# A change to a kernel

A Trainium2 kernel in raw Bass. Each change is traced through the code before it is run; then its result is given, and at the end why.

## The inputs

From the reference program:

~~~python
kernel_name = 'mk_sandwich_d1_jaxref_r4_856e08'
~~~

The reference program's inputs, by name, type and shape:

~~~text
L0_attn_hidden_states: float32 [4, 1024, 512]
L0_attn_W_in: float32 [512, 2048]
L0_attn_b_in: float32 [2048]
L0_attn_conv_w: float32 [4, 1024]
L0_attn_conv_b: float32 [1024]
L0_attn_W_x: float32 [1024, 160]
L0_attn_W_dt: float32 [128, 1024]
L0_attn_b_dt: float32 [1024]
L0_attn_W_out: float32 [1024, 512]
L0_attn_b_out: float32 [512]
L0_attn_a_log: float32 [1024, 16]
L0_attn_d_param: float32 [1024]
L0_ffn_SU_ug: float32 [512]
L0_ffn_SU_dp: float32 [2048]
L0_ffn_Wscale_ug: float32 [4096]
L0_ffn_Wscale_dp: float32 [512]
L0_ffn_W_up: float32 [2048, 512]
L0_ffn_W_gate: float32 [2048, 512]
L0_ffn_W_down: float32 [512, 2048]
~~~

## The kernel

This version passes the check below. Parts that the changes do not touch are left out, as marked.

~~~python
import concourse.bass as bass
from concourse import mybir
from contextlib import ExitStack
F32 = mybir.dt.float32
F32R = mybir.dt.float32r
ALU = mybir.AluOpType
ACT = mybir.ActivationFunctionType
P = 128
DM, DI, NST, DTR, KC = 512, 1024, 16, 128, 4
FF = 2048
BATCH, SEQ = 4, 1024
TOK = BATCH * SEQ
EPS = 1e-5
BIG = 3.0e38
T = 256
TB = T // P
NCH = TOK // T
CPB = SEQ // T
KT = DM // P
DT = DI // P
HALO = KC - 1
def wait_first(eng, sem, value, passed):
    eng.wait_ge(sem, value)
    eng.sem_inc(passed, 1)
def mamba_block(nc, x, W, scratch_bc, x2):
    ctx = ExitStack()
    with ctx:
        def sb(name, shape, dt=F32):
            return ctx.enter_context(nc.sbuf_tensor(name, shape, dt))
        def pb(name, shape):
            return ctx.enter_context(nc.psum_tensor(name, shape, F32))
        def sem(name):
            return ctx.enter_context(nc.semaphore(name))
        w_in = sb("w_in", [P, KT, 2 * DI])
        w_x = sb("w_x", [P, DT, DTR + 2 * NST])
        w_dt = sb("w_dt", [P, DI])
        w_out = sb("w_out", [P, DT, DM])
        taps = sb("taps", [P, DT, KC])
        diag = sb("diag", [P, DT * KC, P])
        ident = sb("ident", [P, P])
# ... lines 41 to 44 left out
        b_out = sb("b_out", [1, DM])
        ones = sb("ones", [1, P])
        a_neg = sb("a_neg", [P, DT, NST])
        lim = sb("lim", [P, NCH + 1, 2])
        lim_now = sb("lim_now", [P, 2])
# ... lines 50 to 60 left out
        xnT = [sb(f"xnT{i}", [P, KT, T]) for i in range(2)]
        hid = sb("hid", [P, DT, HALO + T])
        soft_e = hid[:, :, 0:T]
        soft_w = sb("soft_w", [P, DT, T])
        conv = [sb(f"conv{i}", [P, DT, T]) for i in range(2)]
        delta = [sb(f"delta{i}", [P, DT, T]) for i in range(2)]
# ... lines 67 to 74 stand in the diff
        dbx = [sb(f"dbx{i}", [P, DT, T]) for i in range(2)]
# ... lines 76 to 81 stand in the diff
        pX = pb("pX", [P, 2, DM])
        loaded = sem("loaded"); setup_d = sem("setup_d"); setup_p = sem("setup_p"); setup_a = sem("setup_a")
        x_in = sem("x_in"); res_in = sem("res_in"); x2_stored = sem("x2_stored")
        stats_done = sem("stats_done"); mv_done = sem("mv_done"); veps_done = sem("veps_done")
        rstd_done = sem("rstd_done"); xn_done = sem("xn_done")
        halo_done = sem("halo_done"); lim_done = sem("lim_done")
        m_filled = sem("m_filled"); m_evac = sem("m_evac")
        conv_done = sem("conv_done"); gate_done = sem("gate_done")
        bc_stored = sem("bc_stored")
# ... lines 91 to 97 stand in the diff
        rstd2_done = sem("rstd2_done"); shift2_done = sem("shift2_done"); res_done = sem("res_done")
# ... lines 99 to 112 stand in the diff
                return i
# ... lines 114 to 119 stand in the diff
            iteration(0, 0, False, True)
            def pair(p):
                for j in range(2):
                    iteration(2 * p + (1 + j), (1 + j) % 2, True, True)
            return pair, lambda: (iteration(NCH - 1, (NCH - 1) % 2, True, False), epilogue())
        def run(eng, iteration, front0, epilogue):
            pair, finish = schedule(iteration, front0, epilogue)
            with eng.Fori(0, (NCH - 2) // 2) as p:
                pair(p)
            finish()
        @block.sync
        def _(sp):
            sp.dma_start(xb[:, :, :], x[0, :, :].rearrange("(a p) m -> p a m", p=P)).then_inc(x_in, 16)
            sp.dma_start(w_in[:, :, :], W["W_in"].rearrange("(k p) n -> p k n", p=P)).then_inc(loaded, 16)
            for dst, name in ((taps[:, :, :], "conv_w"), (b_in[:, :], "b_in"), (b_conv[:, :], "conv_b"),
                              (b_dt[:, :], "b_dt"), (d_skip[:, :], "d_param"), (a_neg[:, :, :], "a_log")):
                sp.dma_start(dst, W[name]).then_inc(loaded, 16)
            sp.dma_start(ident[:, :], W["ident"]).then_inc(loaded, 16)
            sp.dma_start(w_x[:, :, :], W["W_x"].rearrange("(k p) n -> p k n", p=P)).then_inc(loaded, 16)
            sp.dma_start(w_dt[:, :], W["W_dt"]).then_inc(loaded, 16)
            sp.dma_start(w_out[:, :, :], W["W_out"].rearrange("(k p) n -> p k n", p=P)).then_inc(loaded, 16)
            sp.dma_start(b_out[:, :], W["b_out"].rearrange("(a n) -> a n", a=1)).then_inc(loaded, 16)
            sp.dma_start(ones[:, :], W["ones"]).then_inc(loaded, 16)
            def b_rows(c, g):
# ... lines 144 to 159 stand in the diff
                        wait_first(sp, m_filled, KT, sp_passed)
                    elif not isinstance(c, int):
                        wait_first(sp, m_filled, unit(c - 1, O_XT + KT - 1) + 1, sp_passed)
                    sp.dma_start(xb[:, :, :], x[bass.ds(c + 1, 1), :, :].rearrange("q (a p) m -> p (q a) m", p=P)).then_inc(x_in, 16)
                if has_back:
                    if has_front:
                        wait_first(sp, m_filled, unit(c, O_XT + KT - 1) + 1, sp_passed)
                    sp.dma_start(xb[:, :, :], x[bass.ds(c - 1, 1), :, :].rearrange("q (a p) m -> p (q a) m", p=P)).then_inc(res_in, 16)
                def more_rows(groups):
# ... lines 169 to 182 stand in the diff
                sp.dma_start(x2[NCH - 1, :, :].rearrange("(a p) m -> p a m", p=P), xb[:, :, :]).then_inc(x2_stored, 16)
                wait_first(sp, x2_stored, 16 * NCH, sp_passed)
            run(sp, iteration, front0, epilogue)
        @block.tensor
        def _(pe):
            def take(i, number):
                if i % 2 == 0 and not (isinstance(number, int) and number < 4):
                    pe.wait_ge(m_evac, number - 2)
            def slot_of(i):
                return i % 4
            def xT(c, kt, par):
# ... lines 194 to 197 left out
                for tb in range(TB):
                    mm = pe.transpose(pM[:, slot_of(O_XT + kt), tb * P:(tb + 1) * P],
                                      xb[:, tb, kt * P:(kt + 1) * P], ident[:, :])
                mm.then_inc(m_filled, 1)
            def in_proj(c, i, column, src):
                take(i, unit(c, i))
                for kt in range(KT):
                    mm = pe.matmul(pM[:, slot_of(i), :], w_in[:, kt, column:column + P], src[:, kt, :],
                                   start=(kt == 0), stop=(kt == KT - 1))
                mm.then_inc(m_filled, 1)
            def hidden(c, dt, par):
                if dt == 0:
                    pe.wait_ge(m_evac, unit(c, O_XT + KT - 1) + 1)
                in_proj(c, O_HID + dt, dt * P, xnT[1 - par])
            def conv_taps(c, dt):
                if dt == 0:
                    pe.wait_ge(m_evac, unit(c, O_HID + DT - 1) + 1)
                take(O_CONV + dt, unit(c, O_CONV + dt))
                for k in range(KC):
                    mm = pe.matmul(pM[:, slot_of(O_CONV + dt), :], diag[:, dt * KC + k, :], hid[:, dt, k:k + T],
                                   start=(k == 0), stop=(k == KC - 1))
# ... lines 219 to 237 stand in the diff
                              start=True, stop=True).then_inc(m_filled, 1)
            def gates(c, dt, par, has_front):
                n = gate_unit(c, dt, has_front)
                take(dt, n)
                for kt in range(KT):
                    mm = pe.matmul(pM[:, slot_of(dt), :], w_in[:, kt, DI + dt * P:DI + (dt + 1) * P], xnT[par][:, kt, :],
                                   start=(kt == 0), stop=(kt == KT - 1))
                mm.then_inc(m_filled, 1)
            def turn_h(c, n):
# ... lines 247 to 253 stand in the diff
                        mm = pe.transpose(hT[i % 2][:, dt * P:(dt + 1) * P], h[n % 2][:, dt, tb * P:(tb + 1) * P], ident[:, :])
                    mm.then_inc(h_turned, 1)
            def turn_y(c):
                pe.wait_ge(acc_done, c * (NST * TB))
                for j in range(DT // 2):
                    if j >= 2:
                        pe.wait_ge(y_skip, (c - 1) * DT + 2 * (j - 1))
                    for a in range(2):
                        for tb in range(TB):
# ... lines 263 to 298 stand in the diff
                for kt in range(KT):
                    xT(-1, kt, 1)
                for dt in range(DT):
                    hidden(-1, dt, 1)
                pe.wait_ge(setup_d, DT * KC)
# ... lines 304 to 315 stand in the diff
            def full(i, number):
                act.wait_ge(m_filled, number + (2 if i % 2 == 0 else 1))
            def xT(c, par):
                for kt in range(KT):
                    full(kt, unit(c, O_XT + kt))
                    act.activation(xnT[1 - par][:, kt, :], pM[:, kt, :], ACT.Copy).then_inc(m_evac, 1)
            def hidden(c, dt, par):
                if dt == 0:
                    act.wait_ge(halo_done, c + 2)
                full(O_HID + dt, unit(c, O_HID + dt))
                act.activation(hid[:, dt, HALO:], pM[:, (O_HID + dt) % 4, :], ACT.Identity,
# ... lines 327 to 350 stand in the diff
                                   bias=b_dt[:, dt:dt + 1]).then_inc(m_evac, 1)
            def soft_exp(c, par):
                act.wait_ge(m_evac, unit(c, O_DT + DT - 1) + 1)
                act.activation(soft_e, delta[1 - par][:, :, :], ACT.Abs).then_inc(e_done, 1)
                act.wait_ge(e_done, 2 * (c + 1) + 1)
                act.activation(soft_e, soft_e, ACT.Exp, scale=-1.0).then_inc(e_done, 1)
# ... lines 357 to 404 stand in the diff
                xT(-1, 1)
                for dt in range(DT):
                    hidden(-1, dt, 1)
# ... lines 408 to 419 stand in the diff
                dve.wait_ge(x_in, 16 * (c + 2))
                for tb in range(TB):
                    dve.bn_stats(stats[:, tb, :], xb[:, tb, :]).then_inc(stats_done, 1)
                for tb in range(TB):
                    wait_first(dve, stats_done, TB * (c + 1) + tb + 1, dve_passed)
                    dve.bn_aggr(mv[:, tb, :], stats[:, tb, :]).then_inc(mv_done, 1)
# ... lines 426 to 439 left out
            def soft_q(c):
                dve.wait_ge(w_done, c + 2)
                dve.scalar_tensor_tensor(soft_e, soft_w[:, :, :], -1.0, soft_e, ALU.add, ALU.subtract).then_inc(q_done, 1)
            def soft_end(c, par):
                dve.wait_ge(ln_done, c + 2)
                dve.tensor_tensor(soft_w[:, :, :], soft_w[:, :, :], soft_e, ALU.subtract).then_inc(lq_done, 1)
                dve.wait_ge(lq_done, c + 2)
                dve.scalar_tensor_tensor(delta[1 - par][:, :, :], delta[1 - par][:, :, :], 0.0, soft_w[:, :, :],
                                         ALU.max, ALU.add).then_inc(delta_done, 1)
            def scans(c, n):
                dve.wait_ge(dbx_done, c * NST + n + 1)
# ... lines 451 to 460 stand in the diff
                    cn = bcT[par][:, tb, NST + n:NST + n + 1]
                    dve.wait_ge(h_turned, c * (NST * TB) + i + 1)
                    if n == 0:
                        if not (isinstance(c, int) and c == 0):
                            dve.wait_ge(y_turned, (DT // 2) * c)
                        dve.tensor_scalar(acc[:, tb, :], hT[i % 2][:, :], cn, None, ALU.mult).then_inc(acc_done, 1)
                    else:
                        dve.wait_ge(acc_done, c * (NST * TB) + i - TB + 1)
                        dve.scalar_tensor_tensor(acc[:, tb, :], hT[i % 2][:, :], cn, acc[:, tb, :],
                                                 ALU.mult, ALU.add).then_inc(acc_done, 1)
# ... lines 471 to 477 left out
            def out_stats(c, tb):
                dve.wait_ge(out_mm, TB * (c - 1) + tb + 1)
                dve.bn_stats(stats2[:, tb, :], pX[:, tb, :]).then_inc(st2_done, 1)
                wait_first(dve, st2_done, TB * (c - 1) + tb + 1, dve_passed)
                dve.bn_aggr(mv2[:, tb, :], stats2[:, tb, :]).then_inc(mv2_done, 1)
            def out_norm(c):
# ... lines 484 to 488 left out
                for tb in range(TB):
                    dve.wait_ge(shift2_done, TB * (c - 1) + tb + 1)
                    dve.tensor_scalar(xb[:, tb, :], xb[:, tb, :], shift2[:, tb:tb + 1], None, ALU.add).then_inc(res_done, 1)
                for tb in range(TB):
                    dve.wait_ge(res_done, TB * (c - 1) + tb + 1)
                    dve.scalar_tensor_tensor(xb[:, tb, :], pX[:, tb, :], rstd2[:, tb:tb + 1], xb[:, tb, :],
                                             ALU.mult, ALU.add).then_inc(z_done, 1)
            def iteration(c, par, has_back, has_front):
                for n in range(NST):
                    if n == 0 and has_front:
                        norm_stats(c)
                    scans(c, n)
# ... lines 501 to 506 stand in the diff
                    if n == 1 and has_back:
# ... lines 508 to 523 stand in the diff
                dve.wait_ge(loaded, 16 * NLOAD)
                for dt in range(DT):
                    for k in range(KC):
                        dve.tensor_scalar(diag[:, dt * KC + k, :], ident[:, :], taps[:, dt, k:k + 1], None,
                                          ALU.mult).then_inc(setup_d, 1)
                dve.wait_ge(setup_a, 1)
                dve.tensor_scalar(a_neg[:, :, :], a_neg[:, :, :], -1.0, None, ALU.mult).then_inc(setup_d, 1)
                soft_q(-1)
                soft_end(-1, 1)
            def epilogue():
                add_h(NCH - 1, NST - 1, (NCH - 1) % 2)
                skip(NCH, NCH % 2)
                for tb in range(TB):
                    out_stats(NCH, tb)
                out_norm(NCH)
            run(dve, iteration, front0, epilogue)
        @block.gpsimd
        def _(pool):
            def rsqrt(c, which):
                m, ve, r, sm, sv, sr = ((mv, veps, rstd, mv_done, veps_done, rstd_done),
                                        (mv2, veps2, rstd2, mv2_done, veps2_done, rstd2_done))[which]
                wait_first(pool, sm, TB * (c + 1), pool_passed)
                pool.tensor_scalar(ve[:, :], m[:, :, 1], EPS, 1.0, ALU.add, ALU.mult).then_inc(sv, 1)
                pool.wait_ge(sv, c + 1)
                pool.tensor_tensor(r[:, :], ve[:, :], half[:, :], ALU.pow).then_inc(sr, 1)
            def b_times_u(c, n, par):
                g = n // NBG
# ... lines 551 to 566 stand in the diff
                if not (isinstance(c, int) and c < 0):
                    pool.wait_ge(dbx_done, NST * (c + 1))
                pool.tensor_tensor(u[:, :, :], delta[1 - par][:, :, :], conv[1 - par][:, :, :], ALU.mult).then_inc(u_done, 1)
# ... lines 570 to 608 stand in the diff
            run(pool, iteration, front0, epilogue)
HT = FF // P
T2 = 512
TB2 = T2 // P
NCH2 = TOK // T2
HALVES = 2
FH = FF // HALVES
FT = FH // P
def hadamard_block(nc, W, scratch_w):
    ctx = ExitStack()
    with ctx:
        def sb(name, shape, dt=F32):
            return ctx.enter_context(nc.sbuf_tensor(name, shape, dt))
        def sem(name):
            return ctx.enter_context(nc.semaphore(name))
# ... lines 624 to 647 left out
        before = [sum(len(s) for _, s in JOBS[:j]) for j in range(len(JOBS) + 1)]
# ... lines 649 to 722 left out
        def _(act):
            act.wait_ge(su_done, 2)
            for i in range(len(JOBS) * TILES):
# ... lines 726 to 729 left out
                scale = su_ug[:, t // 4:t // 4 + 1] if j < 2 else su_dp[:, t:t + 1]
                act.activation(scaled[i % 2][:, :], ps[i % 4][:, :], ACT.Copy, scale=scale).then_inc(evac, 1)
def ffn_block(nc, x2, W, scratch_w, scratch_part, out):
    ctx = ExitStack()
    with ctx:
        def sb(name, shape, dt=F32):
            return ctx.enter_context(nc.sbuf_tensor(name, shape, dt))
        def pb(name):
            return ctx.enter_context(nc.psum_tensor(name, [P, T2], F32))
        def sem(name):
            return ctx.enter_context(nc.semaphore(name))
# ... lines 741 to 744 left out
        xT = [sb(f"xT_{s}", [P, KT, T2], F32R) for s in ("hi", "lo")]
# ... lines 746 to 750 left out
        ident = sb("ident2", [P, P])
# ... lines 752 to 769 left out
        sp_passed, dve_passed, pool_passed = (sem(f"f_{e}_passed") for e in ("sp", "dve", "pool"))
        o_normed = sem("o_normed"); o_done = sem("o_done"); out_stored = sem("out_stored")
        PIECES = 2 * KT + FT // 2
        def piece(half_no, q):
            if q < 2 * KT:
                kt, which = divmod(q, 2)
# ... lines 776 to 780 left out
        def run(eng, weights, first_front, step):
            for half_no in range(HALVES):
                weights(half_no)
                first_front(half_no * NCH2)
                step(half_no, 0, half_no * NCH2, True)
                with eng.Fori(1, NCH2 - 1) as ck:
                    step(half_no, ck, half_no * NCH2, True)
                step(half_no, NCH2 - 1, half_no * NCH2, False)
# ... lines 789 to 846 left out
        def _(pe):
            pe.wait_ge(small_in, 32)
            def front(step_no):
                pe.wait_ge(xn_done, TB2 * (step_no + 1))
                for kt in range(KT):
                    if kt >= 2:
                        pe.wait_ge(x_lo, KT * step_no + kt - 1)
                    for tb in range(TB2):
                        mm = pe.transpose(pT[kt % 2][:, tb * P:(tb + 1) * P], xs[:, tb, kt * P:(kt + 1) * P], ident[:, :])
                    mm.then_inc(xT_filled, 1)
            PASSES = ((0, 0), (0, 1), (1, 0))
            def step(half_no, ck, base, more):
                i = ck + base
                pe.wait_ge(x_lo, KT * (i + 1))
                for ft in range(FT):
                    for bank, which, freed, filled in ((pg, 1, silu_done, gate_mm), (pu, 0, p_done, up_mm)):
                        if ft >= 2:
                            pe.wait_ge(freed, FT * i + ft - 1)
                        for kt in range(KT):
                            for n, (a, b) in enumerate(PASSES):
                                lo = which * FH + ft * P
                                mm = pe.matmul(bank[ft % 2][:, :], wug[a][:, kt, lo:lo + P], xT[b][:, kt, :],
# ... lines 869 to 873 left out
                for tb in range(TB2):
# ... lines 875 to 878 left out
                    for ft in range(FT):
                        for n, (a, b) in enumerate(PASSES):
                            mm = pe.matmul(po[tb % 2][:, :], prod[a][:, ft, tb * P:(tb + 1) * P], wd[b][:, ft, :],
# ... lines 882 to 885 left out
        def _(act):
# ... lines 887 to 900 left out
            def step(half_no, ck, base, more):
                i = ck + base
                for ft in range(FT):
# ... lines 904 to 907 left out
                    act.activation(s_gate[ft % 2][:, :], pg[ft % 2][:, :], ACT.Silu,
                                   scale=scale_ug[:, HT + f:HT + f + 1]).then_inc(silu_done, 1)
# ... lines 910 to 993 left out
def kernel(**inputs):
# ... lines 995 to 998 left out
    arrays, W = {}, {}
    def give(name, a):
        a = np.ascontiguousarray(a)
        arrays[f"in_{name}"] = a
        W[name] = nc.dram_tensor(f"in_{name}", a.shape, mybir.dt.from_np(a.dtype), kind="ExternalInput").ap()
    by_partition = ("b_in", "conv_b", "b_dt", "d_param", "SU_ug", "SU_dp", "Wscale_ug")
    for name in _INS:
# ... lines 1006 to 1013 left out
        elif short in by_partition:
            a = a.reshape(-1, P).T
        give(short, a)
    give("ident", np.eye(P, dtype=np.float32))
    h = np.ones((1, 1), np.float32)
    while len(h) < P:
        h = np.block([[h, h], [h, -h]])
    give("h128", h)
    give("ones", np.ones((1, P), np.float32))
    out = nc.dram_tensor("out", (TOK, DM), F32, kind="ExternalOutput").ap()
    scratch_bc = nc.dram_tensor("scratch_bc", (NCH, 2 * NST, T), F32, kind="Internal").ap()
    x = W["hidden_states"].rearrange("b l m -> (b l) m").rearrange("(c t) m -> c t m", t=T)
    x2 = nc.dram_tensor("scratch_x2", (TOK, DM), F32, kind="Internal").ap()
    scratch_w = [nc.dram_tensor(f"scratch_w_{n}", shape, F32, kind="Internal").ap()
                 for n, shape in (("up", (DM, FF)), ("gate", (DM, FF)), ("down", (FF, DM)))]
    scratch_part = nc.dram_tensor("scratch_part", (NCH2, T2, DM), F32, kind="Internal").ap()
    hadamard_block(nc, W, scratch_w)
    mamba_block(nc, x, W, scratch_bc, x2.rearrange("(c t) m -> c t m", t=T))
    ffn_block(nc, x2.rearrange("(c t) m -> c t m", t=T2), W, scratch_w, scratch_part,
              out.rearrange("(c t) m -> c t m", t=T2))
    r = run_bass_kernel_spmd(nc, [arrays], core_ids=[0])
    return r.results[0]["out"].reshape(BATCH, SEQ, DM)
~~~

## The check

Each version is built for the chip and then run in the instruction-level simulator with its race detector on. The run must end, and the outputs must be finite and agree with the reference within bounds. A version can fail by a data race, a semaphore race, a deadlock, NaN or inf, wrong values, a read of memory that it has not written, or a refusal by the build. The simulator fills memory that was never written with NaN and refuses most reads of bytes that still belong to an earlier tile.

## Change 1, to the kernel above

~~~diff
--- before.py
+++ after.py
@@ -67,8 +67,8 @@
         gate = sb("gate", [P, DT, T])
         u = sb("u", [P, DT, T])
         dtin = soft_w[:, 0, :]
-        bc = soft_w[0:2 * NST, 1, :]
-        bcT = [sb(f"bcT{i}", [P, TB, 2 * NST]) for i in range(2)]
+        bc = soft_w[0:TB * 2 * NST, 1, 0:P]
+        bcT = [sb(f"bcT{i}", [P, P // (2 * NST), 2 * NST]) for i in range(2)]
         NBG = 2
         NG = NST // NBG
         bb = [sb(f"bb{i}", [P, NBG, T]) for i in range(2)]
@@ -76,6 +76,7 @@
         h = [sb(f"h{i}", [P, DT, T]) for i in range(2)]
         da = sb("da", [P, DT, T])
         carry = sb("carry", [P, NST, DT])
+        da0 = sb("da0", [P, NST, DT])
         acc = sb("acc", [P, TB, DI])
         hT = [pb(f"hT{i}", [P, DI]) for i in range(2)]
         pM = pb("pM", [P, 4, T])
@@ -91,7 +92,7 @@
         bb_in = [sem("bb_in0"), sem("bb_in1")]
         e_done = sem("e_done"); w_done = sem("w_done"); q_done = sem("q_done"); ln_done = sem("ln_done")
         lq_done = sem("lq_done"); delta_done = sem("delta_done"); u_done = sem("u_done")
-        da_done = sem("da_done"); dbx_done = sem("dbx_done"); scan_done = sem("scan_done")
+        da_done = sem("da_done"); da0_raw = sem("da0_raw"); da0_done = sem("da0_done"); inject_done = sem("inject_done"); prod_done = sem("prod_done"); dbx_done = sem("dbx_done"); scan_done = sem("scan_done")
         carry_done = sem("carry_done"); h_turned = sem("h_turned"); acc_done = sem("acc_done")
         y_turned = sem("y_turned"); y_skip = sem("y_skip"); y_gated = sem("y_gated"); out_mm = sem("out_mm")
         st2_done = sem("st2_done"); mv2_done = sem("mv2_done"); veps2_done = sem("veps2_done")
@@ -99,14 +100,14 @@
         z_done = sem("z_done")
         NLOAD = 13
         sp_passed, pe_passed, dve_passed, pool_passed = (sem(f"{e}_passed") for e in ("sp", "pe", "dve", "pool"))
-        FRONT_UNITS = ["xT"] * KT + ["hid"] * DT + ["conv"] * DT + ["dtin", "bc"] + ["bcT"] * TB + ["dt"] * DT
+        FRONT_UNITS = ["xT"] * KT + ["hid"] * DT + ["conv"] * DT + ["dtin", "bcT"] + ["bc"] * TB + ["dt"] * DT
         U_FRONT, U_ALL = len(FRONT_UNITS), len(FRONT_UNITS) + DT
         assert U_FRONT % 4 == 0 and U_ALL % 4 == 0
         O_XT, O_HID, O_CONV = 0, KT, KT + DT
         O_DTIN = O_CONV + DT
-        O_BC = O_DTIN + 1
-        O_BCT = O_BC + 1
-        O_DT = O_BCT + TB
+        O_BCT = O_DTIN + 1
+        O_BC = O_BCT + 1
+        O_DT = O_BC + TB
         O_GATE = U_FRONT
         def unit(c, i):
             if isinstance(c, int) and c < 0:
@@ -114,6 +115,15 @@
             return c * U_ALL + (U_FRONT + i)
         def gate_unit(c, i, has_front):
             return unit(c, i + (O_GATE if has_front else 0))
+        PE_GATES = {12: (0, 1), 13: (2, 3), 14: (4, 5)}
+        PE_GATES_LATE = {0: (6, 7)}
+        PE_HID = {2: (0, 1, 2), 3: (3, 4, 5), 4: (6, 7)}
+        PE_CONV = {5: (0, 1), 6: (2, 3), 7: (4, 5), 8: (6, 7)}
+        PE_OUT = {4: (0, 1), 5: (2, 3), 6: (4, 5), 7: (6, 7), 8: (8, 9), 9: range(10, 15), 11: range(15, 18)}
+        OUT_FIRST = (5, 11)
+        ACT_HID_MID = {4: (0, 1), 5: (4, 5), 6: (6, 7)}
+        ACT_HID_END = {4: (2, 3)}
+        ACT_CONV = {7: (0, 1), 8: (2, 3), 9: (4, 5), 10: (6, 7)}
         block = ctx.enter_context(nc.Block())
         def schedule(iteration, front0, epilogue):
             front0()
@@ -144,16 +154,21 @@
                 sp.dma_start(bb[g % 2][:, :, :],
                              scratch_bc[bass.ds(c, 1), NBG * g:NBG * (g + 1), :].broadcast_to([P, NBG, T])
                              ).then_inc(bb_in[g % 2], 16)
-            def front_store(c1, first):
-                wait_first(sp, m_evac, unit(c1 - 1, O_BC) + 1, sp_passed)
-                sp.dma_start(scratch_bc[bass.ds(c1, 1), :, :].rearrange("a n t -> (a n) t"), bc[:, :]).then_inc(bc_stored, 16)
-                wait_first(sp, bc_stored, 16 * (c1 + 1), sp_passed)
+            def store_bc(c1):
+                wait_first(sp, m_evac, unit(c1 - 1, O_BC + TB - 1) + 1, sp_passed)
+                for tb in range(TB):
+                    sp.dma_start(scratch_bc[bass.ds(c1, 1), :, tb * P:(tb + 1) * P].rearrange("a n t -> (a n) t"),
+                                 bc[2 * NST * tb:2 * NST * (tb + 1), :]).then_inc(bc_stored, 16)
+            def first_rows(c1, g, first):
+                if g == 0:
+                    wait_first(sp, bc_stored, 16 * TB * (c1 + 1), sp_passed)
+                if not first:
+                    wait_first(sp, dbx_done, (c1 - 1) * NST + NST - NBG + NBG * g, sp_passed)
+                b_rows(c1, g)
+            def front0():
+                store_bc(0)
                 for g in range(2):
-                    if not first:
-                        wait_first(sp, dbx_done, (c1 - 1) * NST + NST - NBG + NBG * g, sp_passed)
-                    b_rows(c1, g)
-            def front0():
-                front_store(0, True)
+                    first_rows(0, g, True)
             def iteration(c, par, has_back, has_front):
                 if has_front:
                     if isinstance(c, int) and c == 0:
@@ -169,14 +184,17 @@
                     for g in groups:
                         wait_first(sp, dbx_done, c * NST + NBG * (g - 1), sp_passed)
                         b_rows(c, g)
-                more_rows(range(2, 6))
+                more_rows(range(2, NG))
+                if has_front:
+                    store_bc(c + 1)
+                    first_rows(c + 1, 0, False)
                 if has_back:
                     wait_first(sp, z_done, TB * c, sp_passed)
                     sp.dma_start(x2[bass.ds(c - 1, 1), :, :].rearrange("q (a p) m -> p (q a) m", p=P), xb[:, :, :]).then_inc(x2_stored, 16)
+                if has_front:
+                    first_rows(c + 1, 1, False)
+                if has_back:
                     wait_first(sp, x2_stored, 16 * c, sp_passed)
-                more_rows(range(6, NG))
-                if has_front:
-                    front_store(c + 1, False)
             def epilogue():
                 sp.dma_start(xb[:, :, :], x[NCH - 1, :, :].rearrange("(a p) m -> p a m", p=P)).then_inc(res_in, 16)
                 wait_first(sp, z_done, TB * NCH, sp_passed)
@@ -219,19 +237,23 @@
                 mm.then_inc(m_filled, 1)
             def x_proj(c, par):
                 pe.wait_ge(conv_done, c + 2)
-                for i, lo, m in ((O_DTIN, 0, DTR), (O_BC, DTR, 2 * NST)):
-                    take(i, unit(c, i))
+                take(O_DTIN, unit(c, O_DTIN))
+                for dt in range(DT):
+                    mm = pe.matmul(pM[:, slot_of(O_DTIN), :], w_x[:, dt, 0:DTR], conv[1 - par][:, dt, :],
+                                   start=(dt == 0), stop=(dt == DT - 1))
+                mm.then_inc(m_filled, 1)
+                for tb in range(TB):
                     for dt in range(DT):
-                        mm = pe.matmul(pM[0:m, slot_of(i), :], w_x[:, dt, lo:lo + m], conv[1 - par][:, dt, :],
+                        mm = pe.matmul(pM[:, slot_of(O_BCT), tb * 2 * NST:(tb + 1) * 2 * NST],
+                                       conv[1 - par][:, dt, tb * P:(tb + 1) * P], w_x[:, dt, DTR:],
                                        start=(dt == 0), stop=(dt == DT - 1))
-                    mm.then_inc(m_filled, 1)
-            def dt_proj(c):
-                pe.wait_ge(m_evac, unit(c, O_BC) + 1)
-                take(O_BCT, unit(c, O_BCT))
-                pe.sem_inc(pe_passed, 1)
-                for tb in range(TB):
-                    pe.transpose(pM[:, slot_of(O_BCT + tb), 0:2 * NST], bc[:, tb * P:(tb + 1) * P],
-                                 ident[0:2 * NST, 0:2 * NST]).then_inc(m_filled, 1)
+                mm.then_inc(m_filled, 1)
+            def dt_proj(c, par):
+                pe.wait_ge(m_evac, unit(c, O_BCT) + 1)
+                for tb in range(TB):
+                    take(O_BC + tb, unit(c, O_BC + tb))
+                    pe.transpose(pM[:, slot_of(O_BC + tb), 0:P], bcT[1 - par][:, :, :].rearrange("p a n -> p (a n)"),
+                                 ident[:, :]).then_inc(m_filled, 1)
                 for dt in range(DT):
                     take(O_DT + dt, unit(c, O_DT + dt))
                     pe.matmul(pM[:, slot_of(O_DT + dt), :], w_dt[:, dt * P:(dt + 1) * P], dtin[:, :],
@@ -247,7 +269,7 @@
                 for tb in range(TB):
                     i = TB * n + tb
                     if tb == 0:
-                        pe.wait_ge(scan_done, c * (NST * DT) + DT * (n + 1))
+                        pe.wait_ge(scan_done, c * (NST * 2) + 2 * (n + 1))
                     if not (isinstance(c, int) and c == 0 and i < 2):
                         pe.wait_ge(acc_done, c * (NST * TB) + i - 1)
                     for dt in range(DT):
@@ -263,36 +285,43 @@
                             mm = pe.transpose(pX[:, j % 2, a * T + tb * P:a * T + (tb + 1) * P],
                                               acc[:, tb, (2 * j + a) * P:(2 * j + a + 1) * P], ident[:, :])
                     mm.then_inc(y_turned, 1)
-            def out_proj(c, tb, par):
-                if tb == 0:
-                    pe.wait_ge(y_gated, c)
-                for dt in range(DT):
-                    pe.matmul(pX[:, tb, :], conv[1 - par][:, dt, tb * P:(tb + 1) * P], w_out[:, dt, :],
-                              start=(dt == 0), stop=False)
-                pe.matmul(pX[:, tb, :], ones[:, :], b_out[:, :], start=False, stop=True).then_inc(out_mm, 1)
+            def out_proj(c, steps):
+                for i in steps:
+                    tb, dt = divmod(i, DT + 1)
+                    if i == 0:
+                        pe.wait_ge(y_gated, c)
+                    if dt < DT:
+                        pe.matmul(pX[:, tb, :], gate[:, dt, tb * P:(tb + 1) * P], w_out[:, dt, :], start=(dt == 0), stop=False)
+                    else:
+                        pe.matmul(pX[:, tb, :], ones[:, :], b_out[:, :], start=False, stop=True).then_inc(out_mm, 1)
             def iteration(c, par, has_back, has_front):
                 for n in range(NST):
                     if n:
                         turn_h(c, n - 1)
                     elif has_back:
                         turn_h(c - 1, NST - 1)
-                    if has_back and n == 1:
-                        turn_y(c)
-                    if has_back and n in (3, 4):
-                        out_proj(c, n - 3, par)
+                    if has_back:
+                        for dt in PE_GATES_LATE.get(n, ()):
+                            gates(c - 1, dt, 1 - par, True)
+                        if n == 1:
+                            turn_y(c)
+                        if n in OUT_FIRST:
+                            out_proj(c, PE_OUT[n])
                     if has_front:
                         if n == 1:
                             for kt in range(KT):
                                 xT(c, kt, par)
-                        for dt in {1: (0, 1), 2: (2, 3, 4, 5), 5: (6, 7)}.get(n, ()):
+                        for dt in PE_HID.get(n, ()):
                             hidden(c, dt, par)
-                        for dt in {6: (0, 1, 2, 3), 7: (4, 5, 6, 7)}.get(n, ()):
+                        for dt in PE_CONV.get(n, ()):
                             conv_taps(c, dt)
-                        if n == 9:
+                        if n == 10:
                             x_proj(c, par)
-                        if n == 10:
-                            dt_proj(c)
-                    for dt in {11: (0, 1), 12: (2, 3), 13: (4, 5), 14: (6, 7)}.get(n, ()):
+                        if n == 11:
+                            dt_proj(c, par)
+                    if has_back and n in PE_OUT and n not in OUT_FIRST:
+                        out_proj(c, PE_OUT[n])
+                    for dt in PE_GATES.get(n, ()):
                         gates(c, dt, par, has_front)
             def front0():
                 pe.wait_ge(loaded, 16 * NLOAD)
@@ -304,12 +333,13 @@
                 for dt in range(DT):
                     conv_taps(-1, dt)
                 x_proj(-1, 1)
-                dt_proj(-1)
+                dt_proj(-1, 1)
             def epilogue():
                 turn_h(NCH - 1, NST - 1)
+                for dt in (6, 7):
+                    gates(NCH - 1, dt, (NCH - 1) % 2, False)
                 turn_y(NCH)
-                for tb in range(TB):
-                    out_proj(NCH, tb, NCH % 2)
+                out_proj(NCH, range(TB * (DT + 1)))
             run(pe, iteration, front0, epilogue)
         @block.scalar
         def _(act):
@@ -327,24 +357,26 @@
                                bias=b_in[:, dt:dt + 1]).then_inc(m_evac, 1)
             def conv_out(c, dt, par):
                 if dt == 0 and not (isinstance(c, int) and c < 1):
-                    act.wait_ge(out_mm, TB * c)
+                    act.wait_ge(y_gated, c)
                 full(O_CONV + dt, unit(c, O_CONV + dt))
                 act.activation(conv[1 - par][:, dt, :], pM[:, (O_CONV + dt) % 4, :], ACT.Identity,
                                bias=b_conv[:, dt:dt + 1]).then_inc(m_evac, 1)
             def conv_silu(c, par):
                 act.wait_ge(m_evac, unit(c, O_CONV + DT - 1) + 1)
                 act.activation(conv[1 - par][:, :, :], conv[1 - par][:, :, :], ACT.Silu).then_inc(conv_done, 1)
-            def x_proj(c):
+            def x_proj(c, par):
                 full(O_DTIN, unit(c, O_DTIN))
+                if not (isinstance(c, int) and c < 0):
+                    act.wait_ge(delta_done, c + 1)
                 act.activation(dtin[:, :], pM[:, O_DTIN % 4, :], ACT.Copy).then_inc(m_evac, 1)
-                full(O_BC, unit(c, O_BC))
-                if not (isinstance(c, int) and c < 0):
-                    act.wait_ge(bc_stored, 16 * (c + 1))
-                act.activation(bc[:, :], pM[0:2 * NST, O_BC % 4, :], ACT.Copy).then_inc(m_evac, 1)
+                full(O_BCT, unit(c, O_BCT))
+                act.activation(bcT[1 - par][:, 0:TB, :],
+                               pM[:, O_BCT % 4, 0:TB * 2 * NST].rearrange("p (a n) -> p a n", a=TB), ACT.Copy).then_inc(m_evac, 1)
             def dt_proj(c, par):
                 for tb in range(TB):
-                    full(O_BCT + tb, unit(c, O_BCT + tb))
-                    act.activation(bcT[1 - par][:, tb, :], pM[:, (O_BCT + tb) % 4, 0:2 * NST], ACT.Copy).then_inc(m_evac, 1)
+                    rows = slice(tb * 2 * NST, (tb + 1) * 2 * NST)
+                    full(O_BC + tb, unit(c, O_BC + tb))
+                    act.activation(bc[rows, :], pM[rows, (O_BC + tb) % 4, 0:P], ACT.Copy).then_inc(m_evac, 1)
                 for dt in range(DT):
                     full(O_DT + dt, unit(c, O_DT + dt))
                     act.activation(delta[1 - par][:, dt, :], pM[:, (O_DT + dt) % 4, :], ACT.Identity,
@@ -357,48 +389,58 @@
             def soft_ln(c):
                 act.wait_ge(q_done, c + 2)
                 act.activation(soft_w[:, :, :], soft_w[:, :, :], ACT.Ln).then_inc(ln_done, 1)
-            def exps(c, n, par, tiles):
-                if n == 0:
+            def first_decay(c):
+                act.wait_ge(da0_raw, c + 2)
+                act.activation(da0[:, :, :], da0[:, :, :], ACT.Exp).then_inc(da0_done, 1)
+            def exps(c, n, par, hf):
+                if n == 0 and hf == 0:
                     act.wait_ge(delta_done, c + 1)
-                for dt in tiles:
-                    i = DT * n + dt
-                    if not (isinstance(c, int) and c == 0 and n == 0):
-                        act.wait_ge(scan_done, c * (NST * DT) + i - DT + 1)
-                    act.activation(da[:, dt, :], delta[par][:, dt, :], ACT.Exp,
-                                   scale=a_neg[:, dt, n:n + 1]).then_inc(da_done, 1)
+                if not (isinstance(c, int) and c == 0 and n == 0):
+                    act.wait_ge(scan_done, c * (NST * 2) + 2 * n + hf - 1)
+                for dt in range(hf * DT // 2, (hf + 1) * DT // 2):
+                    e = act.activation(da[:, dt, 1:], delta[par][:, dt, 1:], ACT.Exp, scale=a_neg[:, dt, n:n + 1])
+                e.then_inc(da_done, 1)
             def gates(c, dt, has_front):
                 if dt == 0 and not (isinstance(c, int) and c == 0):
-                    act.wait_ge(y_gated, c)
+                    act.wait_ge(out_mm, TB * c)
                 full(dt, gate_unit(c, dt, has_front))
                 act.activation(gate[:, dt, :], pM[:, dt % 4, :], ACT.Identity,
                                bias=b_in[:, DT + dt:DT + dt + 1]).then_inc(m_evac, 1)
+            def late_gates(c, has_front, which):
+                for dt in which:
+                    gates(c, dt, has_front)
+                if which and which[-1] == DT - 1:
+                    act.wait_ge(m_evac, gate_unit(c, DT - 1, has_front) + 1)
+                    act.activation(gate[:, :, :], gate[:, :, :], ACT.Silu).then_inc(gate_done, 1)
             def iteration(c, par, has_back, has_front):
                 for n in range(NST):
                     if has_front and n == 14:
                         soft_ln(c)
-                    exps(c, n, par, range(DT // 2))
+                    exps(c, n, par, 0)
+                    if has_front:
+                        for dt in ACT_HID_MID.get(n, ()):
+                            hidden(c, dt, par)
+                        for dt in ACT_CONV.get(n, ()):
+                            conv_out(c, dt, par)
+                        if n == 10:
+                            conv_silu(c, par)
+                        if n == 12:
+                            x_proj(c, par)
+                    for dt in {14: (0, 1), 15: (2, 3)}.get(n, ()):
+                        gates(c, dt, has_front)
+                    if has_back:
+                        late_gates(c - 1, True, {0: (4, 5), 2: (6, 7)}.get(n, ()))
+                    if n == 0 and not (isinstance(c, int) and c == 0):
+                        first_decay(c - 1)
+                    exps(c, n, par, 1)
                     if has_front:
                         if n == 2:
                             xT(c, par)
-                        for dt in {3: (0, 1), 4: (2, 3, 4, 5), 6: (6, 7)}.get(n, ()):
+                        for dt in ACT_HID_END.get(n, ()):
                             hidden(c, dt, par)
-                        for dt in {8: (0, 1, 2, 3), 9: (4, 5, 6, 7)}.get(n, ()):
-                            conv_out(c, dt, par)
-                        if n == 11:
-                            x_proj(c)
-                    for dt in {13: (0, 1), 14: (2, 3), 15: (4, 5)}.get(n, ()):
-                        gates(c, dt, has_front)
-                    exps(c, n, par, range(DT // 2, DT))
-                    if has_front:
-                        if n == 9:
-                            conv_silu(c, par)
                         if n == 12:
                             dt_proj(c, par)
                             soft_exp(c, par)
-                for dt in (6, 7):
-                    gates(c, dt, has_front)
-                act.wait_ge(m_evac, gate_unit(c, DT - 1, has_front) + 1)
-                act.activation(gate[:, :, :], gate[:, :, :], ACT.Silu).then_inc(gate_done, 1)
             def front0():
                 act.wait_ge(loaded, 16 * NLOAD)
                 act.activation(a_neg[:, :, :], a_neg[:, :, :], ACT.Exp).then_inc(setup_a, 1)
@@ -408,12 +450,15 @@
                 for dt in range(DT):
                     conv_out(-1, dt, 1)
                 conv_silu(-1, 1)
-                x_proj(-1)
+                x_proj(-1, 1)
                 dt_proj(-1, 1)
                 soft_exp(-1, 1)
                 soft_ln(-1)
                 act.wait_ge(setup_d, DT * KC + 1)
-            run(act, iteration, front0, lambda: None)
+                first_decay(-1)
+            def epilogue():
+                late_gates(NCH - 1, False, (4, 5, 6, 7))
+            run(act, iteration, front0, epilogue)
         @block.vector
         def _(dve):
             def norm_stats(c):
@@ -451,10 +496,18 @@
                 if not (isinstance(c, int) and c == 0 and n < 2):
                     dve.wait_ge(h_turned, c * (NST * TB) + TB * (n - 1))
                     dve.wait_ge(carry_done, c * NST + n - 1)
-                for dt in range(DT):
-                    dve.wait_ge(da_done, c * (NST * DT) + DT * n + dt + 1)
-                    dve.tensor_tensor_scan(h[n % 2][:, dt, :], da[:, dt, :], dbx[n % 2][:, dt, :],
-                                           carry[:, n, dt:dt + 1], ALU.mult, ALU.add).then_inc(scan_done, 1)
+                for hf in range(2):
+                    tiles = slice(hf * DT // 2, (hf + 1) * DT // 2)
+                    row = lambda t: t[:, tiles, :].rearrange("p d t -> p (d t)")
+                    dve.wait_ge(da_done, c * (NST * 2) + 2 * n + hf + 1)
+                    dve.tensor_tensor_scan(row(h[n % 2]), row(da), row(dbx[n % 2]), 0.0,
+                                           ALU.mult, ALU.add).then_inc(scan_done, 1)
+            def save(c, n):
+                dve.wait_ge(scan_done, c * (NST * 2) + 2 * (n + 1))
+                if not (isinstance(c, int) and c == 0):
+                    dve.wait_ge(dbx_done, c * NST + n + 1)
+                dve.tensor_scalar(carry[:, n, :], h[n % 2][:, :, T - 1], lim_now[:, 1:2], lim_now[:, 0:1],
+                                  ALU.min, ALU.max).then_inc(carry_done, 1)
             def add_h(c, n, par):
                 for tb in range(TB):
                     i = TB * n + tb
@@ -501,6 +554,7 @@
                     if n == 0:
                         if has_back:
                             add_h(c - 1, NST - 1, 1 - par)
+                            save(c - 1, NST - 1)
                         if has_front:
                             halo(c)
                             norm(c)
@@ -508,16 +562,17 @@
                         skip(c, par)
                     if n:
                         add_h(c, n - 1, par)
-                    if has_back and n in (4, 5):
-                        out_stats(c, n - 4)
-                    if has_back and n == 6:
+                        save(c, n - 1)
+                    if has_back and n in (9, 12):
+                        out_stats(c, (n - 9) // 3)
+                    if has_back and n == 13:
                         out_norm(c)
                     if has_front and n == 12:
                         soft_q(c)
                     if has_front and n == 13:
                         soft_end(c, par)
             def front0():
-                dve.wait_ge(setup_p, 5 + NCH // CPB + 1)
+                dve.wait_ge(setup_p, 7 + NCH // CPB + 1)
                 norm_stats(-1)
                 halo(-1)
                 norm(-1)
@@ -551,16 +606,29 @@
                 if n % NBG == 0:
                     pool.wait_ge(bb_in[g % 2], 16 * ((NG // 2) * c + g // 2 + 1))
                 if not (isinstance(c, int) and c == 0 and n < 2):
-                    pool.wait_ge(scan_done, c * (NST * DT) + DT * (n - 1))
+                    pool.wait_ge(scan_done, c * (NST * 2) + 2 * (n - 1))
                 rows = bb[g % 2][:, n % NBG:n % NBG + 1, :].broadcast_to([P, DT, T])
-                pool.tensor_tensor(dbx[n % 2][:, :, :], u[:, :, :], rows, ALU.mult).then_inc(dbx_done, 1)
-            def save(c, n):
-                wait_first(pool, scan_done, c * (NST * DT) + DT * (n + 1), pool_passed)
-                pool.tensor_scalar(carry[:, n, :], h[n % 2][:, :, T - 1], lim_now[:, 0:1], lim_now[:, 1:2],
-                                   ALU.max, ALU.min).then_inc(carry_done, 1)
+                if isinstance(c, int) and c == 0:
+                    pool.tensor_tensor(dbx[n % 2][:, :, :], u[:, :, :], rows, ALU.mult).then_inc(dbx_done, 1)
+                    return
+                pool.tensor_tensor(dbx[n % 2][:, :, :], u[:, :, :], rows, ALU.mult).then_inc(prod_done, 1)
+                if n == 0:
+                    pool.wait_ge(da0_done, c + 1)
+                pool.wait_ge(carry_done, (c - 1) * NST + n + 1)
+                pool.tensor_tensor(da0[:, n, :], da0[:, n, :], carry[:, n, :], ALU.mult).then_inc(inject_done, 1)
+                pool.wait_ge(inject_done, (c - 1) * NST + n + 1)
+                pool.wait_ge(prod_done, (c - 1) * NST + n + 1)
+                pool.tensor_tensor(dbx[n % 2][:, :, 0], dbx[n % 2][:, :, 0], da0[:, n, :], ALU.add).then_inc(dbx_done, 1)
+            def decay0(c, par):
+                pool.wait_ge(delta_done, c + 2)
+                if isinstance(c, int) and c == -1:
+                    pool.wait_ge(setup_d, DT * KC + 1)
+                pool.tensor_tensor(da0[:, :, :], a_neg[:, :, :].rearrange("p d n -> p n d"),
+                                   delta[1 - par][:, :, 0:1].rearrange("p d a -> p a d").broadcast_to([P, NST, DT]),
+                                   ALU.mult).then_inc(da0_raw, 1)
             def one_plus_e(c):
                 pool.wait_ge(e_done, 2 * (c + 2))
-                wait_first(pool, bc_stored, 16 * (c + 2), pool_passed)
+                wait_first(pool, bc_stored, 16 * TB * (c + 2), pool_passed)
                 pool.tensor_scalar(soft_w[:, :, :], soft_e, 1.0, 1.0, ALU.add, ALU.mult).then_inc(w_done, 1)
             def make_u(c, par):
                 pool.wait_ge(delta_done, c + 2)
@@ -570,39 +638,37 @@
             def gating(c, par):
                 pool.wait_ge(y_skip, DT * c)
                 pool.wait_ge(gate_done, c)
-                pool.tensor_tensor(conv[1 - par][:, :, :], conv[1 - par][:, :, :], gate[:, :, :], ALU.mult).then_inc(y_gated, 1)
+                pool.tensor_tensor(gate[:, :, :], conv[1 - par][:, :, :], gate[:, :, :], ALU.mult).then_inc(y_gated, 1)
             def iteration(c, par, has_back, has_front):
                 pool.wait_ge(u_done, c + 1)
                 for n in range(NST):
-                    if n == 2 and has_front:
-                        pool.wait_ge(lim_done, c + 2)
-                    if n >= 2:
-                        save(c, n - 2)
                     b_times_u(c, n, par)
                     if n == 1 and has_front:
                         rsqrt(c + 1, 0)
                     if n == 3 and has_back:
                         gating(c, par)
-                    if has_back and n == 7:
+                    if has_back and n == 13:
                         rsqrt(c - 1, 1)
                     if has_front and n == 13:
                         one_plus_e(c)
-                for n in (NST - 2, NST - 1):
-                    save(c, n)
-                    if n == NST - 2 and has_front:
-                        make_u(c, par)
+                if has_front:
+                    make_u(c, par)
+                    decay0(c, par)
             def front0():
                 pool.memset(hid[:, :, :], 0.0).then_inc(setup_p, 1)
-                pool.memset(carry[:, :, :], 0.0).then_inc(setup_p, 1)
+                pool.memset(da[:, :, 0:1], 0.0).then_inc(setup_p, 1)
+                for t in bcT:
+                    pool.memset(t[:, TB:, :], 0.0).then_inc(setup_p, 1)
                 pool.memset(half[:, :], -0.5).then_inc(setup_p, 1)
                 pool.memset(lim[:, :, 0:1], -BIG).then_inc(setup_p, 1)
                 pool.memset(lim[:, :, 1:2], BIG).then_inc(setup_p, 1)
-                pool.wait_ge(setup_p, 5)
+                pool.wait_ge(setup_p, 7)
                 for c in range(0, NCH + 1, CPB):
                     pool.memset(lim[:, c, :], 0.0).then_inc(setup_p, 1)
                 rsqrt(0, 0)
                 one_plus_e(-1)
                 make_u(-1, 1)
+                decay0(-1, 1)
             def epilogue():
                 gating(NCH, NCH % 2)
                 rsqrt(NCH - 1, 1)
~~~

### Trace

1. Hunks in order.
 - Buffers: `bc` becomes 64 partitions of `soft_w[.,1,0:P]`; each `bcT` grows to [P,4,32]; `da0` [P,16,8] is new.
 - Semaphores: `da0_raw`, `da0_done`, `inject_done` and `prod_done` are new.
 - Units: one `bcT` (21), two `bc` (22, 23), `dt` from 24. New schedule tables.
 - SP: `store_bc` with two DMAs, `first_rows`, new order around the x2 store.
 - PE: `x_proj` with swapped operands, `dt_proj` transposing `bcT`, stepped `out_proj` from `gate`, late gates.
 - ACT: exps skip column 0 and increment once per half; gates 4..7 move to the next iteration; `first_decay`.
 - DVE: two fused scans per state, `save`, later output statistics.
 - Pool: carry injection, `decay0`, gating into `gate`, new memsets.

2. Recurrence values. The fused scan runs over 4*256 elements with initial 0.0. Does state leak between dt tiles? `pool.memset(da[:, :, 0:1], 0.0)` zeroes column 0, and exps write only `da[:, dt, 1:]`, so every tile restarts at `dbx[..,0]`. For c>=1, Pool adds `da0*carry` there, and da0 = exp(a_neg*delta[..,0]) in n,d order. That equals the old first step. Chunk 0 needs no carry. At chunks 4, 8 and 12, `lim` is zero, so min 0 then max 0 gives carry 0. The values close.

3. Setup counts. The first memsets are hid, da, two bcT, half and two lim = 7, then range(0,17,4) = 5. DVE waits for 7+4+1 = 12. The bcT padding is written before DVE's `halo_done`, on which ACT `hidden` waits, and PE's `m_evac` wait follows ACT. The padding is initialised and ordered before the transpose.

4. Scan counts are now 32 per chunk. For n=5, hf=1, ACT waits 2*5+1-1 = 10, which is scan (4,1), the last reader of that half. DVE waits da_done 2*5+1+1 = 12. Pool for n=5 waits 8, which is state 3 complete. PE waits 12 for h of state 5. Only the last of four exps increments `da_done`; the Trainium skill's TensorE page says ACT is strict FIFO, so the earlier three precede it. Closed.

5. Does `save` protect carry and h? save(c,n) raises carry_done to 16c+n+1. DVE scans(c,n) needs 16c+n-1, issued one trip earlier. save(c-1,15) runs at n=0, after scans(c,0) wrote h[0], and reads h[1]; scans(c,1) comes later and needs 16c. Pool c=1, n=15 needs 16, produced at DVE n=0. No cycle.

6. Injection: prod_done and inject_done start at c=1, so the target (c-1)*16+n+1 is 1 for (1,0). Both are waited for before the column-0 add. DVE sees only the later `dbx_done`. At c=0 the single product increments dbx_done. Each state increments it once.

7. da0 ownership. ACT front0 does first_decay(-1), count 1; iteration 1 does first_decay(0), count 2, and Pool c=1 waits for 2. Iteration 0 never waits on `da0_done`: can decay0(0) overwrite da0 under first_decay(-1)? decay0(0) waits `delta_done` 2, from soft_end(0), which waits ln_done 2, from soft_ln(0), queued on ACT behind first_decay(-1). FIFO order closes it. Later decay0 calls follow the last column-0 add, which Pool has waited on through `dbx_done` in make_u.

8. lim_now. Pool's lim_done wait is gone, and DVE now reads lim_now itself. save(c-1,15) stands before halo(c), so it uses the old limits; save(c,0) stands after it. Whether halo waits lim_done on DVE sits in lines 426 to 439, left out; save(c,0) is separated from that write by norm, scans and several waits. Nothing printed shows a fault.

9. Front units: 4+8+8+2+2+8 = 32, and 40 with gates. Slots 0/1 share one bank and 2/3 the other. Unit 20 takes at 18. Unit 21 shares its bank, and ACT's full(20) waits for both. The two start=True groups in unit 21 are sequential, so clearing bits costs no finished data. Unit 22 takes at 20; unit 24 takes at 22, after bcT is evacuated. No PE write meets an ACT read in a bank.

10. bc layout: the transpose of [P,4*32] puts row 32a+n at token p. ACT copies partitions 32tb..32tb+31 on both sides, and SP stores each to columns tb*P. This matches the scratch layout. Two DMAs add 32 per chunk; waits use 16*TB*(c+1) or (c+2), always the full total.

11. The old ACT wait on bc_stored is removed: is bc overwritten early? x_proj now waits delta_done c+1. Pool's one_plus_e(c-1) waited bc_stored 32*(c+1) before soft_w was rewritten, and soft_end follows that. The store is finished. It also closes dtin against soft_end's reads.

12. Gates. PE does 0..5 at n=12..14 and 6,7 at the next n=0, before xT units. xnT[1-par] is overwritten by ACT only after xT is filled, later on PE. xT kt=2 needs gates 6,7 evacuated at ACT n=2; ACT needs scan(c,1) half 0, which needs turn_h(c-1,15), issued. No cycle. ACT gate 0 waits out_mm 2c before overwriting gate, now read by out_proj. Gating waits gate_done and y_skip. conv_out waits y_gated c, so conv is free. The final chunk uses number 4+2 for gates 6,7 and ACT's epilogue drains 4..7.

13. Hid and conv. PE hid 4 at n=3 needs hid 0,1, evacuated at ACT n=4 mid, after scan(3) half 0, which needs turn_h(1). PE conv 0 at n=5 needs hid 7 at ACT n=6 mid, which needs scan(5) half 0 and turn_h(3). PE dt_proj at n=11 needs ACT n=12 mid, which needs scan(11) half 0 and turn_h(9). All have been issued.

14. Output tail. Steps 0..17 cover 2*9; bias steps 8 and 17 increment out_mm. DVE reads statistics at n=9 and 12, the latter before `soft_q`. Pool does rsqrt at 13 and then one_plus_e; soft_q waits on Pool, which needs only scan 11 and those statistics. DVE out_norm at 13 follows. SP's row load g=7 waits dbx 12, before its z_done wait. turn_y(c) waits for the add after out_norm, so pX is free.

15. SP rows: first_rows waits 14 and 16 in the current chunk, the last uses of bb0 and bb1. x2_stored is awaited at the iteration's end, before xb is reloaded.

16. Space in bytes, large printed buffers. Weights w_in 32768, w_x 5120, w_dt 4096, w_out 16384, diag 16384 make 74752. xb 4096 (shape inferred), xnT 8192, hid 8288, soft_w 8192, conv 16384, delta 16384 bring 136288. gate, u, da, acc at 8192 each, dbx and h at 16384 each, bb 4096 bring 205920. b_out 2048, ident, ones, a_neg, carry and da0 at 512 each, taps 128, bcT 1024 bring 211680. The limit the Trainium skill gives is about 208 KiB, 212992. The remaining vectors are tens of bytes each and lim is 136, several hundred in all. It appears to fit, though some declarations are left out.

17. The forecast is a pass. The riskiest access is decay0(0) rewriting da0 after first_decay(-1), closed by `pool.wait_ge(delta_done, c + 2)` through soft_ln. Residual risk is the lim_now ordering inside halo and the narrow SBUF margin.

Verdict before the run: it passes the check (chance of passing: 77 in 100).

### Result

The version passed the check.

## Why change 1 passed

A near version deadlocked:

~~~text
DeadlockException: Deadlock detected!
simulate(): machine quiescent with 7 timeline(s) still parked — deadlock:
  Core 0: DVE waits for PL, PL waits for SP, SP waits for DVE.
  The program has branches, so an instruction said to be still to come may never run.
  Core 0: DVE is stuck at I-4631 (TensorScalarPtr, kernel.py:480): w_done (Sem122) is 2 and must be >= 3. PL I-5799 (TensorScalarPtr, kernel.py:625) would add 1, but comes 1 instruction after I-5798, where PL is stuck; 1 more instruction would add to it.
[cut]
~~~

From that version to this one (the hunks that bear on the fault; one other is left out):

~~~diff
--- before.py
+++ after.py
@@ -155,16 +155,19 @@
                              scratch_bc[bass.ds(c, 1), NBG * g:NBG * (g + 1), :].broadcast_to([P, NBG, T])
                              ).then_inc(bb_in[g % 2], 16)
-            def front_store(c1, first):
+            def store_bc(c1):
                 wait_first(sp, m_evac, unit(c1 - 1, O_BC + TB - 1) + 1, sp_passed)
                 for tb in range(TB):
                     sp.dma_start(scratch_bc[bass.ds(c1, 1), :, tb * P:(tb + 1) * P].rearrange("a n t -> (a n) t"),
                                  bc[2 * NST * tb:2 * NST * (tb + 1), :]).then_inc(bc_stored, 16)
-                wait_first(sp, bc_stored, 16 * TB * (c1 + 1), sp_passed)
+            def first_rows(c1, g, first):
+                if g == 0:
+                    wait_first(sp, bc_stored, 16 * TB * (c1 + 1), sp_passed)
+                if not first:
+                    wait_first(sp, dbx_done, (c1 - 1) * NST + NST - NBG + NBG * g, sp_passed)
+                b_rows(c1, g)
+            def front0():
+                store_bc(0)
                 for g in range(2):
-                    if not first:
-                        wait_first(sp, dbx_done, (c1 - 1) * NST + NST - NBG + NBG * g, sp_passed)
-                    b_rows(c1, g)
-            def front0():
-                front_store(0, True)
+                    first_rows(0, g, True)
             def iteration(c, par, has_back, has_front):
                 if has_front:
@@ -183,10 +186,14 @@
                         b_rows(c, g)
                 more_rows(range(2, NG))
+                if has_front:
+                    store_bc(c + 1)
+                    first_rows(c + 1, 0, False)
                 if has_back:
                     wait_first(sp, z_done, TB * c, sp_passed)
                     sp.dma_start(x2[bass.ds(c - 1, 1), :, :].rearrange("q (a p) m -> p (q a) m", p=P), xb[:, :, :]).then_inc(x2_stored, 16)
+                if has_front:
+                    first_rows(c + 1, 1, False)
+                if has_back:
                     wait_first(sp, x2_stored, 16 * c, sp_passed)
-                if has_front:
-                    front_store(c + 1, False)
             def epilogue():
                 sp.dma_start(xb[:, :, :], x[NCH - 1, :, :].rearrange("(a p) m -> p a m", p=P)).then_inc(res_in, 16)
~~~

The place most likely to break is the ring DVE, Pool, SP. At n=12 DVE runs `soft_q(c)`, which waits for `w_done` of c+2. Pool's `one_plus_e(c)` supplies it, after waiting for `bc_stored` of 16*TB*(c+2). SP supplies that from `store_bc(c + 1)`. SP's `wait_first(sp, z_done, TB * c, sp_passed)` needs `out_norm`, which this change puts at n=13, behind `soft_q` on DVE.

The passing version calls `store_bc(c + 1)` before the `z_done` wait, so the ring stays open. `first_rows(c + 1, 0, False)` also stands before it, but waits only for the `bc_stored` total of the stores just issued and for offset 14 of `dbx_done`, which Pool reaches before its n=13 rsqrt.

The near version called `front_store(c + 1, False)` after both the `z_done` and `x2_stored` waits. The message gives the same ring. `w_done` is 2 and must be 3, so c=1, the first chunk with `has_back`. Pool likely sat in the wait for 96 on `bc_stored`, and SP likely at `z_done` of 2; the printed part of the message names neither semaphore. The deciding rule comes from the code: a wait blocks everything later in its own engine's stream, so a store must not queue behind a wait whose producer needs that store.

On a chip. No chip run of this version is shown, and a pass in the simulator leaves that open.

The trace in hindsight. The outcome was right, but no step closed the ring that really threatened. Step 14 came nearest and is false: "which needs only scan 11 and those statistics". `one_plus_e` also waits for `e_done` and for `bc_stored` of 32*(c+2), hence for SP's store ahead of `z_done`. Step 15 took up SP's order without placing `store_bc` against that wait. Step 12's "number 4+2 for gates 6,7" is false: `gate_unit` gives 15*40+32+6 = 638, then 639. Step 17 named the `da0` rewrite as riskiest; its closing wait holds, but the near version shows the SP order was what mattered. Step 8 leaned on left-out lines in `halo`, and step 16 on left-out declarations. The pass settles both doubts for the check.

To carry over. When output work on one engine moves to a later trip, follow each wait of the store queue: any store that an earlier wait of that engine depends on must be issued before the queue waits for the moved work.
